# A change to a kernel

A Trainium2 kernel in Tile. Each change is traced through the code before it is run; then its result is given, and at the end why.

## The inputs

From the reference program:

~~~python
kernel_name = 'mk_recurrent_d1_jaxref_r4_5720d6'
~~~

The reference program's inputs, by name, type and shape:

~~~text
L0_attn_x: float32 [2, 2048, 256]
L0_attn_Ws: float32 [16, 256]
L0_attn_bs: float32 [16]
L0_attn_Wi: float32 [16, 256]
L0_attn_bi: float32 [16]
L0_attn_Wo: float32 [256, 16]
L0_attn_bo: float32 [256]
L0_attn_Wg: float32 [256, 256]
L0_attn_bg: float32 [256]
L0_attn_ln_w: float32 [256]
L0_attn_ln_b: float32 [256]
L0_attn_A: float32 [16, 16]
L0_ffn_input_ids: int32 [2, 128]
L0_ffn_gate_w: float32 [16, 256]
L0_ffn_gate_b: float32 [16]
L0_ffn_w13: float32 [16, 256, 256]
L0_ffn_w2: float32 [16, 256, 128]
L0_ffn_w13_s: float32 [256, 256]
L0_ffn_w2_s: float32 [256, 128]
~~~

## The kernel

This version passes the check below. Parts that the changes do not touch are left out, as marked.

~~~python
from contextlib import ExitStack
import concourse.bass as bass
import concourse.tile as tile
from concourse import mybir
from concourse.masks import make_identity, make_upper_triangular
from concourse._compat import with_exitstack
F32 = mybir.dt.float32
F16 = mybir.dt.float16
I32 = mybir.dt.int32
U32 = mybir.dt.uint32
AF = mybir.ActivationFunctionType
ALU = mybir.AluOpType
AX = mybir.AxisListType
LN_EPS = 1e-5
TOPK = 4
# ... lines 16 to 18 left out
def kernel_body(
# ... lines 20 to 22 left out
    WsT: bass.AP,
    bs: bass.AP,
    WiT: bass.AP,
# ... lines 26 to 28 left out
    WgT: bass.AP,
# ... lines 30 to 38 left out
    w2sT: bass.AP,
    out: bass.AP,
):
    nc = tc.nc
    B, S, D = x.shape
    N = AT.shape[0]
    E = gwT.shape[1]
    I = w2T.shape[1]
    P = 128
    NC = D // P
    NG = 4
    J = B * S // (NG * P)
    L = 32
    CH = P * J // L
    T = 2 * P
    PARTS = ((0,), (1, 2), (3,))
    PART = {g: p for p, gs in enumerate(PARTS) for g in gs}
    JT = [len(gs) * J for gs in PARTS]
    RP = [len(gs) * J * P for gs in PARTS]
# ... lines 58 to 64 stand in the diff
    keep = ctx.enter_context(tc.tile_pool(name="keep", bufs=4))
    work = ctx.enter_context(tc.tile_pool(name="work", bufs=2))
    small = ctx.enter_context(tc.tile_pool(name="small", bufs=1))
    ps_gu = ctx.enter_context(tc.tile_pool(name="ps_gu", bufs=2, space=bass.MemoryType.PSUM))
    ps_y = ctx.enter_context(tc.tile_pool(name="ps_y", bufs=2, space=bass.MemoryType.PSUM))
    ps_t = ctx.enter_context(tc.tile_pool(name="ps_t", bufs=2, space=bass.MemoryType.PSUM))
    ps_r = ctx.enter_context(tc.tile_pool(name="ps_r", bufs=1, space=bass.MemoryType.PSUM))
    ps_b = ctx.enter_context(tc.tile_pool(name="ps_b", bufs=1, space=bass.MemoryType.PSUM))
    dram = ctx.enter_context(tc.tile_pool(name="dram", bufs=1, space=bass.MemoryType.DRAM))
    ctx.enter_context(tc.manual_schedule())
    def quarter(t, g):
        half = S // 2
        return t[g // 2, (g % 2) * half : (g % 2 + 1) * half, :].rearrange("(p j) d -> p j d", j=J)
    def rows_of(g):
        return xs[PART[g]].rearrange("(g p j) d -> p g j d", p=P, j=J)[:, PARTS[PART[g]].index(g)]
    xs, ys, scattered = {}, {}, {}
    for h in range(len(PARTS)):
        xs[h] = dram.tile([RP[h], D], F32, tag=f"xs{h}", name=f"xs_{h}")
        ys[h] = dram.tile([TOPK * RP[h] + NT[h] * P, D], F32, tag=f"ys{h}", name=f"ys_{h}")
        scattered[h] = []
    xn = {}
    def load_x(g):
        xn[g] = keep.tile([P, J, D], F32, tag="xn", name=f"xn_{g}", bufs=2)
        for j in range(0, J, 2):
            nc.sync.dma_start(out=xn[g][:, j : j + 2, :], in_=quarter(x, g)[:, j : j + 2, :])
    warm = const.tile([P, 1], F32, name="warm")
# ... lines 91 to 114 stand in the diff
    nc.gpsimd.memset(ones, 1.0)
    iota_i = const.tile([P, E], I32, name="iota_i")
    nc.gpsimd.iota(iota_i, pattern=[[1, E]], base=0, channel_multiplier=0)
    iota_s = const.tile([P, P], F16, name="iota_s")
    nc.gpsimd.iota(iota_s, pattern=[[1, P]], base=0, channel_multiplier=0,
                   allow_small_or_imprecise_dtypes=True)
    val = const.tile([P, JM, TOPK], F32, name="val")
    nc.gpsimd.iota(val, pattern=[[P * J, JM // J], [1, J], [0, TOPK]], base=1,
                   channel_multiplier=J, allow_small_or_imprecise_dtypes=True)
    spare = const.tile([P, NM], F32, name="spare")
    nc.gpsimd.iota(spare, pattern=[[P, NM]], base=0, channel_multiplier=1,
                   allow_small_or_imprecise_dtypes=True)
    kth = const.tile([P, TOPK], F32, name="kth")
    nc.gpsimd.iota(kth, pattern=[[1, TOPK]], base=0, channel_multiplier=0,
                   allow_small_or_imprecise_dtypes=True)
    iota_p = const.tile([P, 1], F32, name="iota_p")
    nc.gpsimd.iota(iota_p, pattern=[[1, 1]], base=0, channel_multiplier=1,
                   allow_small_or_imprecise_dtypes=True)
    before = const.tile([P, P], F32, name="before")
    make_upper_triangular(nc, before, diag=False)
    going = {}
    for n in sorted(set(JT)):
        going[n] = const.tile([P, E, n], F32, name=f"going_{n}")
        nc.gpsimd.memset(going[n], 1.0)
        nc.gpsimd.memset(going[n][:, :, 0:1], 0.0)
    u_tok = const.tile([P, J, NG, 32], F32, name="u_tok")
    nc.gpsimd.memset(u_tok, 0.0)
    nc.gpsimd.memset(u_tok[:, :, :, ONE : ONE + 1], 40.0)
    a_bd = const.tile([P, P], F32, name="a_bd")
    nc.gpsimd.memset(a_bd, 0.0)
    h_in = const.tile([P, CH], F32, name="h_in")
# ... lines 146 to 152 stand in the diff
    w13 = const.tile([P, E, NC, 2 * I], F32, name="w13")
    w2 = const.tile([P, E, D], F32, name="w2")
    wob = const.tile([P, D], F32, name="wob")
    def load_experts():
        for e in range(0, E, 4):
            for c in range(NC):
                nc.sync.dma_start(
                    out=w13[:, e : e + 4, c, :],
                    in_=w13T[e : e + 4, c * P : (c + 1) * P, :].rearrange("e p f -> p e f"),
                )
            nc.sync.dma_start(
                out=w2[:, e : e + 4, :], in_=w2T[e : e + 4].rearrange("e p f -> p e f")
            )
    def load_others():
        nc.sync.dma_start(out=w13s, in_=w13sT.rearrange("(c p) f -> p c f", p=P))
        nc.sync.dma_start(out=w2s, in_=w2sT)
        for g in range(NG):
# ... lines 170 to 203 stand in the diff
        mv = small.tile([P, J, 2], F32, tag="mv", name=f"mv_{g}")
        for j in range(J):
# ... lines 206 to 212 stand in the diff
        rs2[g] = rs[:, 1, :]
        nc.vector.tensor_scalar_add(v[:, 0, :], mv[:, :, 1], LN_EPS)
        nc.vector.reciprocal(t[:, 0, :], v[:, 0, :])
        nc.vector.tensor_mul(v[:, 1, :], t[:, 0, :], mv[:, :, 1])
        nc.vector.tensor_scalar_add(v[:, 1, :], v[:, 1, :], LN_EPS)
        bits = small.tile([P, 2, J], I32, tag="bits", name=f"bits_{g}")
# ... lines 219 to 236 stand in the diff
        for c in range(NC):
            for b in range(2):
# ... lines 239 to 320 stand in the diff
            for jj in range(j, j + 4):
# ... lines 322 to 328 stand in the diff
        for k in range(TOPK):
            nc.vector.tensor_tensor(
# ... lines 331 to 340 stand in the diff
        nc.tensor.matmul(pr[:, 0:E], lhsT=before, rhs=rows, start=True, stop=True)
        nc.tensor.matmul(pr[:, E : 2 * E], lhsT=ones, rhs=rows, start=True, stop=True)
        pos = small.tile([P, E, jt], F32, tag="pos", name=f"pos_{h}")
        nc.vector.tensor_tensor_scan(
# ... lines 345 to 351 stand in the diff
        nt = small.tile([P, E], F32, tag="nt", name=f"nt_{h}")
        nc.vector.tensor_copy(nt, ci)
        end = small.tile([P, 1, E], F32, tag="end", name=f"end_{h}")
        nc.vector.tensor_tensor_scan(end[:, 0, :], ones[:, 0:E], nt, 0.0, ALU.mult, ALU.add)
        off = small.tile([P, E, 1], F32, tag="off", name=f"off_{h}")
        nc.vector.tensor_sub(off[:, :, 0], end[:, 0, :], nt)
        nc.vector.scalar_tensor_tensor(
            off[:, :, 0], off[:, :, 0], float(P), pr[:, 0:E], ALU.mult, ALU.add
        )
# ... lines 361 to 372 stand in the diff
        nc.vector.tensor_copy(slot, sf)
        sa = small.tile([P, jt * TOPK], I32, tag="sa", name=f"sa_{h}")
        nc.vector.tensor_single_scalar(sa, slot, P.bit_length() - 1, op=ALU.logical_shift_right)
        fa = small.tile([P, jt * TOPK], F32, tag="fa", name=f"fa_{h}")
# ... lines 377 to 383 stand in the diff
            hot_b = work.tile([P, TOPK, P], F16, tag="hot_b", name=f"hot_b_{h}_{j}", bufs=3)
            hot_a = work.tile([P, TOPK, ntile], F16, tag="hot_a", name=f"hot_a_{h}_{j}", bufs=3)
            for k in range(TOPK):
                c = j * TOPK + k
                nc.vector.tensor_scalar(
                    hot_b[:, k, :], iota_s, fb[:, c : c + 1], None, ALU.is_equal
                )
                nc.vector.tensor_scalar(
                    hot_a[:, k, :], iota_s[:, 0:ntile], fa[:, c : c + 1], va[:, c : c + 1],
                    ALU.is_equal, ALU.mult,
                )
            for k in range(TOPK):
                nc.tensor.matmul(
# ... lines 397 to 403 stand in the diff
        nc.vector.tensor_scalar(rows_in[h], tok, -1.0, 0.0, ALU.add, ALU.max)
        te = small.tile([P, E], F32, tag="te", name=f"te_{h}")
        nc.vector.tensor_tensor(te, iota_p.broadcast_to([P, E]), end[:, 0, :], ALU.is_ge)
        tf = small.tile([P, 1], F32, tag="tf", name=f"tf_{h}")
        nc.vector.tensor_reduce(tf, te, AX.X, ALU.add)
        pe = ps_t.tile([P, 512], F32, tag="xt", name=f"pe_{h}")
        nc.tensor.matmul(pe[0:1, 0:ntile], lhsT=tf, rhs=ident[:, 0:ntile], start=True, stop=True)
        texp[h] = keep.tile([1, ntile], I32, tag="texp", name=f"texp_{h}")
# ... lines 412 to 418 stand in the diff
            kth.unsqueeze(1).broadcast_to([P, ntile, TOPK]), ALU.is_gt, ALU.mult,
        )
        cho = small.tile([P, ntile], F32, tag="cho", name=f"cho_{h}")
        nc.vector.tensor_reduce(cho, ch, AX.X, ALU.add)
        nc.vector.scalar_tensor_tensor(cho, tok, float(TOPK), cho, ALU.mult, ALU.add)
        free = small.tile([P, ntile], F32, tag="free", name=f"free_{h}")
        nc.vector.tensor_scalar_add(free, spare[:, 0:ntile], float(TOPK * RP[h] + TOPK))
        nc.vector.scalar_tensor_tensor(free, tok, 0.0, free, ALU.is_equal, ALU.mult)
        rows_out[h] = keep.tile([P, ntile], I32, tag="rows_out", name=f"rows_out_{h}", bufs=3)
# ... lines 428 to 444 stand in the diff
    miss = const.tile([P, 1], F32, name="miss")
    n_miss = const.tile([1, 1], I32, name="n_miss")
    per = P // CH
    def at(t, s):
        return t[:, s % J, s // J :: per]
    def run(first):
# ... lines 451 to 457 stand in the diff
                pr, lhsT=a_bd, rhs=(h_in if s == 0 else at(H, s - 1)), start=True, stop=True
            )
# ... lines 460 to 466 stand in the diff
        for g in (1, 3):
            nc.vector.tensor_copy(
                h_in[32 * g : 32 * (g + 1), 0:1], end[32 * (g - 1) : 32 * g, CH - 1 : CH]
            )
    def recurrence():
        for jj in range(0, J, 4):
            pu = ps_t.tile([P, 512], F32, tag="xt", name=f"pu_{jj}")
# ... lines 474 to 484 stand in the diff
        nc.vector.tensor_reduce(miss, ne, AX.X, ALU.add)
# ... lines 486 to 492 stand in the diff
            skip_runtime_bounds_check_because="a count of P * CH comparisons",
        )
        with tc.If(r > 0):
# ... lines 496 to 506 stand in the diff
            skip_runtime_bounds_check_because="a sum of comparisons, at most E - 1",
        )
        return got if isinstance(got, (list, tuple)) else [got]
    def gather(h, t, rows):
        nc.gpsimd.indirect_dma_start(
            out=rows, out_offset=None, in_=xs[h],
            in_offset=bass.IndirectOffsetOnAxis(ap=rows_in[h][:, t : t + 1], axis=0),
        )
    def scatter(h, t, rows):
        ins = nc.gpsimd.indirect_dma_start(
            out=ys[h], out_offset=bass.IndirectOffsetOnAxis(ap=rows_out[h][:, t : t + 1], axis=0),
            in_=rows, in_offset=None,
        )
        tc.declare_no_dep(ins.ins, group=f"scatter{h}", reason="rows differ")
        tc.add_to_no_dep_group(f"scatter{h}", ins.ins)
        scattered[h].append(ins.ins)
    def move_rows(n_out, n_in):
        if 0 <= n_in < len(pairs):
            xrow[n_in] = work.tile([P, 2, D], F32, tag="xrow", name=f"xrow_{n_in}", bufs=4)
        for i in range(2):
            if 0 <= n_out < len(pairs):
                h, t = pairs[n_out]
                scatter(h, t + i, yrow[n_out][:, i, :])
            if 0 <= n_in < len(pairs):
                h, t = pairs[n_in]
                gather(h, t + i, xrow[n_in][:, i, :])
            elif 0 <= n_out < len(pairs):
                nc.gpsimd.memset(tick, 0.0)
    def turn_in(n):
        pt = ps_t.tile([P, NC, 2, P], F32, tag="xt", name=f"xt_{n}")
        for c in range(NC):
            for i in range(2):
                nc.tensor.transpose(pt[:, c, i, :], xrow[n][:, i, c * P : (c + 1) * P], ident)
        xT[n] = work.tile([P, NC, 2, P], F32, tag="xT", name=f"xT_{n}")
        nc.scalar.copy(xT[n], pt)
    def first(n):
        h, t = pairs[n]
        if t % AHEAD == 0:
            m = min(AHEAD, MT[h] - t)
            for i, e in enumerate(experts_of(h, t, m)):
                eid[h, t + i] = e
        gu = ps_gu.tile([P, 2, 2 * I], F32, tag="gu", name=f"gu_{n}")
        for i in range(2):
            for c in range(NC):
                nc.tensor.matmul(
                    gu[:, i, :], lhsT=xT[n][:, c, i, :],
# ... lines 553 to 568 stand in the diff
        for i in range(2):
            nc.tensor.matmul(
                y[:, i, :], lhsT=hid[n][:, i, :], rhs=w2[:, bass.ds(eid[h, t + i], 1), :],
                start=True, stop=True,
            )
        yrow[n] = work.tile([P, 2, D], F32, tag="yrow", name=f"yrow_{n}", bufs=3)
        nc.scalar.copy(yrow[n], y)
    def rest(h):
        r = nc.values_load(
            used[h][0:1, 0:1], min_val=0, max_val=NT[h],
            skip_runtime_bounds_check_because="a sum of tile counts, at most NT",
        )
        with tc.If(r > MT[h]):
            for t in range(MT[h], NT[h]):
                e = experts_of(h, t, 1)[0]
                xr = small.tile([P, D], F32, tag="r_row", name=f"r_row_{h}_{t}")
                gather(h, t, xr)
                pt = ps_r.tile([P, NC, P], F32, tag="rec", name=f"r_xt_{h}_{t}")
                for c in range(NC):
                    nc.tensor.transpose(pt[:, c, :], xr[:, c * P : (c + 1) * P], ident)
                xt = small.tile([P, NC, P], F32, tag="r_t", name=f"r_t_{h}_{t}")
                nc.scalar.copy(xt, pt)
                gu = ps_r.tile([P, 2 * I], F32, tag="rec", name=f"r_gu_{h}_{t}")
                for c in range(NC):
                    nc.tensor.matmul(
                        gu, lhsT=xt[:, c, :], rhs=w13[:, bass.ds(e, 1), c, :],
                        start=(c == 0), stop=(c == NC - 1),
                    )
                hh = small.tile([P, D], F32, tag="r_row", name=f"r_hh_{h}_{t}")
                nc.scalar.activation(hh[:, 0:I], gu[:, 0:I], AF.Silu)
                nc.vector.tensor_mul(hh[:, 0:I], gu[:, I : 2 * I], hh[:, 0:I])
                ph = ps_r.tile([P, P], F32, tag="rec", name=f"r_ph_{h}_{t}")
                nc.tensor.transpose(ph, hh[:, 0:I], ident)
                hT = small.tile([P, NC, P], F32, tag="r_t", name=f"r_hT_{h}_{t}")
                nc.vector.tensor_copy(hT[:, 0, :], ph)
                y = ps_r.tile([P, D], F32, tag="rec", name=f"r_y_{h}_{t}")
                nc.tensor.matmul(
                    y, lhsT=hT[:, 0, :], rhs=w2[:, bass.ds(e, 1), :], start=True, stop=True
                )
# ... lines 608 to 635 stand in the diff
        def load(j):
            y4[j] = work.tile([P, TOPK, D], F32, tag="y4", name=f"y4_{g}_{j}")
            ins = nc.sync.dma_start(
                out=y4[j],
                in_=ys[h][0 : TOPK * RP[h], :].rearrange(
                    "(g p j k) d -> p g j k d", p=P, j=J, k=TOPK
                )[:, gi, j],
            )
            for sins in scattered[h]:
                tc.add_manual_dep(
                    ins.ins, sins.name,
                    mybir.DependencyInfo(mybir.DependencyClass.Sync, mybir.DependencyReason.DATA),
                    reason="all results of the part are scattered",
# ... lines 649 to 655 stand in the diff
            py = ps_y.tile([P, 2, D], F32, tag="y", name=f"ysh_{g}_{j}")
            for b in range(2):
                nc.tensor.matmul(
                    py[:, b, :], lhsT=hhs[g][:, (j + b) * P : (j + b + 1) * P], rhs=w2s,
# ... lines 660 to 683 stand in the diff
    def all_of(part):
        for _ in part:
# ... lines 686 to 751 stand in the diff
    import numpy as _np
    import concourse.bacc as _bacc
    import concourse.tile as _tile
    from concourse import mybir as _mybir
    from concourse.bass_utils import run_bass_kernel_spmd as _run
    def arr(name):
        return _np.asarray(inputs[name])
    laid = {
        "x": arr("L0_attn_x"),
        "WsT": arr("L0_attn_Ws").T,
        "bs": arr("L0_attn_bs")[None, :],
        "WiT": arr("L0_attn_Wi").T,
        "bi": arr("L0_attn_bi")[None, :],
        "WoT": arr("L0_attn_Wo").T,
        "bo": arr("L0_attn_bo")[None, :],
        "WgT": arr("L0_attn_Wg").T,
        "bg": arr("L0_attn_bg")[None, :],
        "ln_w": arr("L0_attn_ln_w")[:, None],
        "ln_b": arr("L0_attn_ln_b")[:, None],
        "AT": arr("L0_attn_A").T,
        "gwT": arr("L0_ffn_gate_w").T,
# ... lines 773 to 775 left out
        "w13sT": arr("L0_ffn_w13_s").T,
        "w2sT": arr("L0_ffn_w2_s").T,
# ... lines 778 to 784 left out
    for i, (shape, dtype) in enumerate(_OUTS):
# ... lines 786 to 792 left out
~~~

## The check

Each version is built for the chip and then run in the instruction-level simulator with its race detector on. The run must end, and the outputs must be finite and agree with the reference within bounds. A version can fail by a data race, a semaphore race, a deadlock, NaN or inf, wrong values, a read of memory that it has not written, or a refusal by the build. The simulator fills memory that was never written with NaN and refuses most reads of bytes that still belong to an earlier tile. Tile gives a tile its slot at its first write; tiles of one tag take their slots in the order in which the code first writes them, while other ready work may be reordered; a deadlock over slots is found when the kernel is built.

## Change 1, to the kernel above

~~~diff
--- before.py
+++ after.py
@@ -58,7 +58,6 @@
     NT = [jt * TOPK + E for jt in JT]
     MT = [40, 74, 40]
     JM, NM = max(JT), max(NT)
-    CAT = D + E + N
     ONE = N
     assert B == 2 and NC == 2 and I == P and J == 8 and N == 16 and max(RP) <= 2048
     const = ctx.enter_context(tc.tile_pool(name="const", bufs=1))
@@ -91,24 +90,26 @@
     nc.vector.memset(warm, 0.0)
     nc.scalar.activation(warm, warm, AF.Silu)
     load_x(0)
-    raw = work.tile([P, NC, CAT], F32, tag="yt", name="raw")
     gw = const.tile([P, NC, E], F32, name="gw")
     nc.scalar.dma_start(out=gw, in_=gwT.rearrange("(c p) e -> p c e", p=P))
     gbb = const.tile([P, E], F32, name="gbb")
     nc.scalar.dma_start(out=gbb, in_=gb.broadcast_to([P, E]))
-    load_x(1)
     lnw = const.tile([P, NC, 1], F32, name="lnw")
     nc.scalar.dma_start(out=lnw, in_=ln_w.rearrange("(c p) o -> p c o", p=P))
+    wsw = const.tile([P, NC, N], F32, name="wsw")
+    nc.scalar.dma_start(out=wsw, in_=WsT.rearrange("(c p) n -> p c n", p=P))
+    wiw = const.tile([P, NC, N], F32, name="wiw")
+    nc.scalar.dma_start(out=wiw, in_=WiT.rearrange("(c p) n -> p c n", p=P))
+    load_x(1)
     lnb = const.tile([P, NC, 1], F32, name="lnb")
     nc.scalar.dma_start(out=lnb, in_=ln_b.rearrange("(c p) o -> p c o", p=P))
-    nc.scalar.dma_start(out=raw[:, :, 0:D], in_=WgT.rearrange("(c p) e -> p c e", p=P))
-    nc.scalar.dma_start(out=raw[:, :, D + E : CAT], in_=WsT.rearrange("(c p) n -> p c n", p=P))
-    wiw = const.tile([P, NC, N], F32, name="wiw")
-    nc.scalar.dma_start(out=wiw, in_=WiT.rearrange("(c p) n -> p c n", p=P))
+    wg = const.tile([P, NC, D], F32, name="wg")
+    nc.scalar.dma_start(out=wg, in_=WgT.rearrange("(c p) e -> p c e", p=P))
     brow = const.tile([1, D + 2 * N], F32, name="brow")
     nc.scalar.dma_start(out=brow[:, 0:D], in_=bg)
     nc.scalar.dma_start(out=brow[:, D : D + N], in_=bs)
     nc.scalar.dma_start(out=brow[:, D + N : D + 2 * N], in_=bi)
+    gin = const.tile([P, NC, E + N], F32, name="gin")
     ident = const.tile([P, P], F32, name="ident")
     make_identity(nc, ident)
     ones = const.tile([P, P], F32, name="ones")
@@ -146,7 +147,6 @@
     nc.gpsimd.memset(h_in, 0.0)
     tick = const.tile([1, 1], F32, name="tick")
     iota = const.tile([P, 1, E], F32, name="iota")
-    wcat = const.tile([P, NC, CAT], F32, name="wcat")
     bcat = const.tile([P, D + N], F32, name="bcat")
     w13s = const.tile([P, NC, 2 * I], F32, name="w13s")
     w2s = const.tile([P, D], F32, name="w2s")
@@ -170,34 +170,33 @@
             nc.sync.dma_start(out=a_bd[32 * g : 32 * g + N, 32 * g : 32 * g + N], in_=AT)
             nc.sync.dma_start(out=wob[32 * g : 32 * g + N, :], in_=WoT)
             nc.sync.dma_start(out=wob[32 * g + ONE : 32 * g + ONE + 1, :], in_=bo)
+    def input_weights():
+        nc.vector.tensor_copy(gin[:, :, 0:E], gw)
+        nc.vector.tensor_add(wsw, wsw, wiw)
+        for c in range(NC):
+            nc.vector.tensor_scalar_mul(gin[:, c, E : E + N], wsw[:, c, :], lnw[:, c, :])
     def weights():
-        nc.vector.tensor_add(raw[:, :, D + E : CAT], raw[:, :, D + E : CAT], wiw)
         nc.vector.tensor_add(brow[:, D : D + N], brow[:, D : D + N], brow[:, D + N : D + 2 * N])
-        yield
-        for c in range(NC):
-            nc.vector.tensor_scalar_mul(wcat[:, c, 0:D], raw[:, c, 0:D], lnw[:, c, :])
-            nc.vector.tensor_copy(wcat[:, c, D : D + E], gw[:, c, :])
-            nc.vector.tensor_scalar_mul(
-                wcat[:, c, D + E : CAT], raw[:, c, D + E : CAT], lnw[:, c, :]
-            )
-            yield
-        lnb_r = work.tile([P, NC, P], F32, tag="yrow", name="lnb_r", bufs=3)
+        lnb_r = work.tile([P, NC, P], F32, tag="xm", name="lnb_r")
         for c in range(NC):
             nc.vector.tensor_scalar_mul(lnb_r[:, c, :], ones, lnb[:, c, :])
-        yield
+        yield 0.6
         pb = ps_t.tile([P, 512], F32, tag="xt", name="pb")
-        for lo, w, at in ((0, D, 0), (D + E, N, D)):
+        for rhs, w, at in ((wg, D, 0), (wsw, N, D)):
             for c in range(NC):
                 nc.tensor.matmul(
-                    pb[:, at : at + w], lhsT=lnb_r[:, c, :], rhs=raw[:, c, lo : lo + w],
+                    pb[:, at : at + w], lhsT=lnb_r[:, c, :], rhs=rhs[:, c, :],
                     start=(c == 0), stop=False,
                 )
             nc.tensor.matmul(
                 pb[:, at : at + w], lhsT=ones[0:1, :], rhs=brow[:, at : at + w],
                 start=False, stop=True,
             )
+        yield 1.2
         nc.vector.tensor_copy(bcat, pb[:, 0 : D + N])
-        yield
+        for c in range(NC):
+            nc.vector.tensor_scalar_mul(wg[:, c, :], wg[:, c, :], lnw[:, c, :])
+        yield 1.0
     gate, hhs, sc, rs2, xnT = {}, {}, {}, {}, {}
     def norms(g):
         st = small.tile([P, J, 6], F32, tag="st", name=f"st_{g}")
@@ -206,7 +205,7 @@
             nc.vector.bn_stats(st[:, j, :], xn[g][:, j, :])
             nc.vector.bn_aggr(mv[:, j, :], st[:, j, :])
             if j % 2:
-                yield
+                yield 1.1
         v = small.tile([P, 2, J], F32, tag="v", name=f"v_{g}")
         t = small.tile([P, 2, J], F32, tag="t", name=f"t_{g}")
         rs = small.tile([P, 2, J], F32, tag="rs", name=f"rs_{g}", bufs=4)
@@ -219,18 +218,19 @@
         nc.vector.tensor_single_scalar(bits, v.bitcast(I32), 1, op=ALU.logical_shift_right)
         nc.vector.tensor_scalar(rs.bitcast(I32), bits, -1.0, RSQRT_GUESS, ALU.mult, ALU.add)
         for _ in range(3):
+            yield 0.4
             nc.vector.tensor_mul(t, v, rs)
             nc.vector.tensor_mul(t, t, rs)
             nc.vector.tensor_scalar(t, t, -0.5, 1.5, ALU.mult, ALU.add)
             nc.vector.tensor_mul(rs, rs, t)
-        yield
+        yield 0.4
         for j in range(J):
             nc.vector.tensor_scalar(
                 xn[g][:, j, :], xn[g][:, j, :], mv[:, j, 0:1], rs[:, 0, j : j + 1],
                 ALU.subtract, ALU.mult,
             )
             if j % 2:
-                yield
+                yield 0.7
         nc.sync.dma_start(out=rows_of(g), in_=xn[g])
     def turn_x(g, jj):
         pt = ps_t.tile([P, NC, T], F32, tag="xt", name=f"pt_{g}_{jj}")
@@ -239,82 +239,100 @@
                 nc.tensor.transpose(
                     pt[:, c, b * P : (b + 1) * P], xn[g][:, jj + b, c * P : (c + 1) * P], ident
                 )
-        xnT[g, jj] = work.tile([P, NC, T], F32, tag="xnT", name=f"xnT_{g}_{jj}", bufs=4)
+        xnT[g, jj] = work.tile([P, NC, T], F32, tag="xnT", name=f"xnT_{g}_{jj}")
         nc.scalar.copy(xnT[g, jj], pt)
     def scores_of(g):
         h, r = PART[g], PARTS[PART[g]].index(g) * J
         if r == 0:
             sc[h] = small.tile([P, JT[h], E], F32, tag="sc", name=f"sc_{h}")
         return sc[h][:, r : r + J, :]
-    def router_first(g):
-        pg = ps_b.tile([P, J, E], F32, tag="tab", name=f"pg_{g}")
+    us = {}
+    def front(g):
+        pg = ps_b.tile([P, J, E + N], F32, tag="tab", name=f"pg_{g}")
         turn_x(g, 0)
+        yield 0.5
         for jj in range(0, J, 2):
             if jj + 2 < J:
                 turn_x(g, jj + 2)
+                yield 0.5
             for b in range(2):
                 for c in range(NC):
                     nc.tensor.matmul(
                         pg[:, jj + b, :], lhsT=xnT[g, jj][:, c, b * P : (b + 1) * P],
-                        rhs=gw[:, c, :], start=(c == 0), stop=(c == NC - 1),
+                        rhs=gin[:, c, :], start=(c == 0), stop=(c == NC - 1),
                     )
-        nc.scalar.activation(scores_of(g), pg, AF.Tanh, scale=0.5)
-    def project(g, scores):
+            yield 0.4
+        nc.scalar.activation(scores_of(g), pg[:, :, 0:E], AF.Tanh, scale=0.5)
+        us[g] = small.tile([P, J, N], F32, tag="us", name=f"us_{g}", bufs=2)
+        nc.scalar.copy(us[g], pg[:, :, E : E + N])
+        yield 0.2
+    def inputs(g):
+        nc.vector.tensor_mul(us[g], us[g], rs2[g].unsqueeze(2).broadcast_to([P, J, N]))
+        nc.vector.tensor_add(
+            u_tok[:, :, g, 0:N], us[g], bcat[:, D : D + N].unsqueeze(1).broadcast_to([P, J, N])
+        )
+        yield 0.5
+    def project(g):
         gate[g] = keep.tile([P, J, D], F32, tag="gate", name=f"gate_{g}")
         hhs[g] = keep.tile([P, J * P], F32, tag="hhs", name=f"hhs_{g}")
-        sm = small.tile([P, J, E + N], F32, tag="sm", name=f"sm_{g}")
-        if scores:
-            turn_x(g, 0)
-            yield
-        for jj in range(0, J, 2):
-            if scores and jj + 2 < J:
-                turn_x(g, jj + 2)
-                yield
-            xT = xnT[g, jj]
+        rows, xT = {}, {}
+        def load(j):
+            rows[j] = work.tile([P, 2, D], F32, tag="xm", name=f"xp_{g}_{j}")
+            nc.sync.dma_start(out=rows[j], in_=rows_of(g)[:, j : j + 2, :])
+        def turned(j):
+            pt = ps_t.tile([P, NC, T], F32, tag="xt", name=f"pp_{g}_{j}")
+            for c in range(NC):
+                for b in range(2):
+                    nc.tensor.transpose(
+                        pt[:, c, b * P : (b + 1) * P], rows[j][:, b, c * P : (c + 1) * P], ident
+                    )
+            xT[j] = work.tile([P, NC, T], F32, tag="xnT", name=f"xpT_{g}_{j}")
+            nc.scalar.copy(xT[j], pt)
+        load(0)
+        load(2)
+        yield 0.1
+        turned(0)
+        yield 0.6
+        for j in range(0, J, 2):
+            pc = ps_y.tile([P, 2, D], F32, tag="y", name=f"pc_{g}_{j}")
             for b in range(2):
-                pc = ps_y.tile([P, 512], F32, tag="y", name=f"pc_{g}_{jj}_{b}")
                 for c in range(NC):
                     nc.tensor.matmul(
-                        pc[:, 0:CAT], lhsT=xT[:, c, b * P : (b + 1) * P], rhs=wcat[:, c, :],
+                        pc[:, b, :], lhsT=xT[j][:, c, b * P : (b + 1) * P], rhs=wg[:, c, :],
                         start=(c == 0), stop=(c == NC - 1),
                     )
-                nc.scalar.copy(sm[:, jj + b, :], pc[:, D:CAT])
+                yield 0.9
+            for b in range(2):
                 nc.vector.scalar_tensor_tensor(
-                    gate[g][:, jj + b, :], pc[:, 0:D], rs2[g][:, jj + b : jj + b + 1],
+                    gate[g][:, j + b, :], pc[:, b, :], rs2[g][:, j + b : j + b + 1],
                     bcat[:, 0:D], ALU.mult, ALU.add,
                 )
-                yield
-            gu = ps_gu.tile([P, 2, T], F32, tag="gu", name=f"gus_{g}_{jj}")
+            gu = ps_gu.tile([P, 2, T], F32, tag="gu", name=f"gus_{g}_{j}")
             for i in range(2):
                 for c in range(NC):
                     nc.tensor.matmul(
-                        gu[:, i, :], lhsT=w13s[:, c, i * I : (i + 1) * I], rhs=xT[:, c, :],
+                        gu[:, i, :], lhsT=w13s[:, c, i * I : (i + 1) * I], rhs=xT[j][:, c, :],
                         start=(c == 0), stop=(c == NC - 1),
                     )
-            hh = hhs[g][:, jj * P : (jj + 2) * P]
+                yield 0.9
+            nc.scalar.activation(gate[g][:, j : j + 2, :], gate[g][:, j : j + 2, :], AF.Tanh, scale=0.5)
+            hh = hhs[g][:, j * P : (j + 2) * P]
             nc.scalar.activation(hh, gu[:, 0, :], AF.Silu)
+            if j + 2 < J:
+                turned(j + 2)
+                if j + 4 < J:
+                    load(j + 4)
+            yield 0.5
             nc.vector.tensor_mul(hh, gu[:, 1, :], hh)
-            yield
-        if scores:
-            nc.scalar.activation(scores_of(g), sm[:, :, 0:E], AF.Tanh, scale=0.5)
-        us = small.tile([P, J, N], F32, tag="us", name=f"us_{g}")
-        nc.vector.tensor_mul(us, sm[:, :, E : E + N], rs2[g].unsqueeze(2).broadcast_to([P, J, N]))
-        nc.vector.tensor_add(
-            u_tok[:, :, g, 0:N], us, bcat[:, D : D + N].unsqueeze(1).broadcast_to([P, J, N])
-        )
-        yield
-        for j in range(0, J, 4):
-            nc.scalar.activation(
-                gate[g][:, j : j + 4, :], gate[g][:, j : j + 4, :], AF.Tanh, scale=0.5
-            )
-            yield
+            yield 0.3
     wk, texp, used, rows_in, rows_out = {}, {}, {}, {}, {}
+    routed = set()
     def route(h):
         s, jt, ntile = sc[h], JT[h], NT[h]
         nc.vector.tensor_scalar(s, s, 0.5, 0.5, ALU.mult, ALU.add)
         bia = small.tile([P, jt, E], F32, tag="bia", name=f"bia_{h}")
         nc.vector.tensor_add(bia, s, gbb.unsqueeze(1).broadcast_to([P, jt, E]))
-        yield
+        yield 0.05 * jt
         m8 = small.tile([P, jt, 8], F32, tag="m8", name=f"m8_{h}")
         i8 = small.tile([P, jt, 8], U32, tag="i8", name=f"i8_{h}")
         for j in range(0, jt, 4):
@@ -322,7 +340,7 @@
                 nc.vector.max(m8[:, jj, :], bia[:, jj, :])
             for jj in range(j, j + 4):
                 nc.vector.max_index(i8[:, jj, :], m8[:, jj, :], bia[:, jj, :])
-            yield
+            yield 1.0
         f8 = small.tile([P, jt, 8, 1], F32, tag="f8", name=f"f8_{h}")
         nc.vector.tensor_copy(f8[:, :, :, 0], i8)
         oh = work.tile([P, jt, TOPK, E], F32, tag="y4", name=f"oh_{h}")
@@ -331,10 +349,11 @@
                 oh[:, :, k, :], f8[:, :, k, :].broadcast_to([P, jt, E]),
                 iota.broadcast_to([P, jt, E]), ALU.is_equal,
             )
-        yield
+            if k % 2:
+                yield 0.05 * jt
         mask = small.tile([P, E, jt], F32, tag="mask", name=f"mask_{h}")
         nc.vector.tensor_reduce(mask, oh.rearrange("p j k e -> p e j k"), AX.X, ALU.add)
-        yield
+        yield 0.07 * jt
         rows = small.tile([P, E], F32, tag="rows", name=f"rows_{h}")
         nc.vector.tensor_reduce(rows, mask, AX.X, ALU.add)
         pr = ps_t.tile([P, 512], F32, tag="xt", name=f"pr_{h}")
@@ -345,7 +364,6 @@
             pos.rearrange("p e j -> p (e j)"), going[jt].rearrange("p e j -> p (e j)"),
             mask.rearrange("p e j -> p (e j)"), 0.0, ALU.mult, ALU.add,
         )
-        yield
         ci = small.tile([P, E], I32, tag="ci", name=f"ci_{h}")
         nc.vector.tensor_scalar_add(ci, pr[:, E : 2 * E], float(P - 1))
         nc.vector.tensor_single_scalar(ci, ci, P.bit_length() - 1, op=ALU.logical_shift_right)
@@ -361,12 +379,12 @@
         nc.vector.scalar_tensor_tensor(
             pos, pos, -1.0, off.broadcast_to([P, E, jt]), ALU.add, ALU.add
         )
-        yield
+        yield 2.0
         tmp = work.tile([P, jt, TOPK, E], F32, tag="y4", name=f"tmp_{h}")
         nc.vector.tensor_mul(
             tmp, oh, pos.rearrange("p e j -> p j e").unsqueeze(2).broadcast_to([P, jt, TOPK, E])
         )
-        yield
+        yield 0.07 * jt
         sf = small.tile([P, jt * TOPK], F32, tag="sf", name=f"sf_{h}")
         nc.vector.tensor_reduce(sf.rearrange("p (j k) -> p j k", k=TOPK), tmp, AX.X, ALU.add)
         slot = small.tile([P, jt * TOPK], I32, tag="slot", name=f"slot_{h}")
@@ -377,7 +395,7 @@
         nc.vector.tensor_copy(fa, sa)
         fb = small.tile([P, jt * TOPK], F32, tag="fb", name=f"fb_{h}")
         nc.vector.scalar_tensor_tensor(fb, fa, -float(P), sf, ALU.mult, ALU.add)
-        yield
+        yield 0.1 * jt
         ptab = ps_b.tile([P, TOPK, ntile], F32, tag="tab", name=f"ptab_{h}")
         va = val.rearrange("p j k -> p (j k)")
         for j in range(jt):
@@ -397,7 +415,7 @@
                     ptab[:, k, :], lhsT=hot_b[:, k, :], rhs=hot_a[:, k, :],
                     start=(j == 0 and k == 0), stop=(j == jt - 1 and k == TOPK - 1),
                 )
-            yield
+            yield 1.4
         tok = small.tile([P, ntile], F32, tag="tok", name=f"tok_{h}")
         nc.vector.tensor_reduce(tok, ptab.rearrange("p k t -> p t k"), AX.X, ALU.add)
         rows_in[h] = keep.tile([P, ntile], I32, tag="rows_in", name=f"rows_in_{h}", bufs=3)
@@ -412,7 +430,7 @@
         nc.vector.tensor_scalar_min(texp[h], pe[0:1, 0:ntile], float(E - 1))
         used[h] = keep.tile([1, 1], I32, tag="used", name=f"used_{h}")
         nc.vector.tensor_copy(used[h], end[0:1, 0, E - 1 : E])
-        yield
+        yield 1.0
         ch = small.tile([P, ntile, TOPK], F32, tag="ch", name=f"ch_{h}")
         nc.vector.scalar_tensor_tensor(
             ch, ptab.rearrange("p k t -> p t k"), 0.0,
@@ -428,17 +446,18 @@
         nc.vector.scalar_tensor_tensor(
             rows_out[h], cho, -float(TOPK), free, ALU.add, ALU.add
         )
-        yield
+        routed.add(h)
+        yield 1.5
         wk[h] = keep.tile([P, jt, TOPK], F32, tag="wk", name=f"wk_{h}")
         nc.vector.tensor_mul(tmp, oh, s.unsqueeze(2).broadcast_to([P, jt, TOPK, E]))
-        yield
+        yield 0.07 * jt
         nc.vector.tensor_reduce(wk[h], tmp, AX.X, ALU.add)
         den = small.tile([P, jt], F32, tag="den", name=f"den_{h}")
         nc.vector.tensor_reduce(den, wk[h], AX.X, ALU.add)
         nc.vector.reciprocal(den, den)
         nc.vector.tensor_scalar_mul(den, den, ROUTE_SCALE)
         nc.vector.tensor_mul(wk[h], wk[h], den.unsqueeze(2).broadcast_to([P, jt, TOPK]))
-        yield
+        yield 0.07 * jt + 0.4
     U = u_tok.rearrange("p j g n -> p j (g n)")
     H = const.tile([P, J, P], F32, name="H")
     end1 = const.tile([P, CH], F32, name="end1")
@@ -451,7 +470,7 @@
         for s in range(L):
             if first and s == 0:
                 nc.scalar.activation(at(H, 0), at(U, 0), AF.Tanh)
-                yield
+                yield 1.0
                 continue
             pr = ps_r.tile([P, CH], F32, tag="rec", name="pr")
             nc.tensor.matmul(
@@ -460,7 +479,7 @@
             hs = small.tile([P, CH], F32, tag="hs", name="hs", bufs=2)
             nc.vector.tensor_add(hs, pr, at(U, s))
             nc.scalar.activation(at(H, s), hs, AF.Tanh)
-            yield
+            yield 1.0
     def hand_on():
         end = at(H, L - 1)
         nc.vector.tensor_copy(h_in[:, 1:CH], end[:, 0 : CH - 1])
@@ -474,11 +493,11 @@
             for j in range(jj, jj + 4):
                 nc.tensor.transpose(pu[:, (j - jj) * P : (j - jj + 1) * P], U[:, j, :], ident)
             nc.vector.tensor_copy(U[:, jj : jj + 4, :], pu.rearrange("p (j t) -> p j t", j=4))
-            yield
+            yield 1.0
         yield from run(True)
         hand_on()
         nc.vector.tensor_copy(end1, at(H, L - 1))
-        yield
+        yield 1.0
         yield from run(False)
         ne = small.tile([P, CH], F32, tag="ne", name="ne")
         nc.vector.tensor_tensor(ne, end1, at(H, L - 1), ALU.not_equal)
@@ -486,7 +505,7 @@
         pn = ps_r.tile([P, CH], F32, tag="rec", name="pn")
         nc.tensor.matmul(pn[0:1, 0:1], lhsT=miss, rhs=ones[:, 0:1], start=True, stop=True)
         nc.vector.tensor_copy(n_miss, pn[0:1, 0:1])
-        yield
+        yield 1.0
     def general():
         r = nc.values_load(
             n_miss[0:1, 0:1], min_val=0, max_val=P * CH,
@@ -496,11 +515,11 @@
             with tc.For_i(0, 2 * CH, 1):
                 hand_on()
                 all_of(run(False))
-        yield
+        yield 1.0
     PE = [mybir.EngineType.PE]
     AHEAD = 8
     pairs = [(h, t) for h in range(len(PARTS)) for t in range(0, MT[h], 2)]
-    eid, xrow, xT, hid, yrow = {}, {}, {}, {}, {}
+    eid, xrow, xT, gus, hid, yrow = {}, {}, {}, {}, {}, {}
     def experts_of(h, t, n):
         _, got = nc.values_load_multi_w_load_instructions(
             texp[h][0:1, t : t + n], engines=PE, min_val=0, max_val=E - 1,
@@ -553,16 +572,17 @@
                     rhs=w13[:, bass.ds(eid[h, t + i], 1), c, :],
                     start=(c == 0), stop=(c == NC - 1),
                 )
-        hh = work.tile([P, 2, I], F32, tag="hh", name=f"hh_{n}")
-        nc.scalar.activation(hh, gu[:, :, 0:I], AF.Silu)
-        nc.vector.tensor_mul(hh, gu[:, :, I : 2 * I], hh)
-        hid[n] = hh
+        hid[n] = work.tile([P, 2, I], F32, tag="hh", name=f"hh_{n}")
+        nc.scalar.activation(hid[n], gu[:, :, 0:I], AF.Silu)
+        gus[n] = gu
+    def times(n):
+        nc.vector.tensor_mul(hid[n], gus[n][:, :, I : 2 * I], hid[n])
     def turn(n):
         ph = ps_t.tile([P, 2, P], F32, tag="xt", name=f"ph_{n}")
         for i in range(2):
             nc.tensor.transpose(ph[:, i, :], hid[n][:, i, :], ident)
         hid[n] = work.tile([P, 2, P], F32, tag="hT", name=f"hT_{n}")
-        nc.vector.tensor_copy(hid[n], ph)
+        nc.scalar.copy(hid[n], ph)
     def second(n):
         h, t = pairs[n]
         y = ps_y.tile([P, 2, D], F32, tag="y", name=f"y_{n}")
@@ -608,28 +628,30 @@
                 yr = small.tile([P, D], F32, tag="r_row", name=f"r_yr_{h}_{t}")
                 nc.vector.tensor_copy(yr, y)
                 scatter(h, t, yr)
-        yield
+        yield 1.0
     def gated(g):
         xm = {}
         def load(j):
             xm[j] = work.tile([P, 2, D], F32, tag="xm", name=f"xm_{g}_{j}")
             nc.sync.dma_start(out=xm[j], in_=rows_of(g)[:, j : j + 2, :])
         load(0)
-        yield
+        load(2)
+        yield 0.1
         for j in range(0, J, 2):
-            if j + 2 < J:
-                load(j + 2)
             po = ps_y.tile([P, 2, D], F32, tag="y", name=f"po_{g}_{j}")
             for b in range(2):
                 nc.tensor.matmul(
                     po[:, b, :], lhsT=H[32 * g : 32 * g + ONE + 1, j + b, :],
                     rhs=wob[32 * g : 32 * g + ONE + 1, :], start=True, stop=True,
                 )
+            yield 0.9
             o = gate[g][:, j : j + 2, :]
             nc.vector.scalar_tensor_tensor(o, o, 1.0, po, ALU.add, ALU.mult)
-            yield
+            yield 0.8
             nc.vector.scalar_tensor_tensor(o, o, 0.5, xm[j], ALU.mult, ALU.add)
-            yield
+            if j + 4 < J:
+                load(j + 4)
+            yield 0.8
     def finish(g):
         h, gi = PART[g], PARTS[PART[g]].index(g)
         y4, xr = {}, {}
@@ -649,7 +671,7 @@
                 )
         load(0)
         load(1)
-        yield
+        yield 0.1
         for j in range(0, J, 2):
             xr = work.tile([P, 2, D], F32, tag="xr", name=f"xr_{g}_{j}")
             nc.sync.dma_start(out=xr, in_=quarter(x, g)[:, j : j + 2, :])
@@ -660,24 +682,24 @@
                     start=True, stop=True,
                 )
             yt = work.tile([P, 2, D], F32, tag="yt", name=f"yt_{g}_{j}")
-            for b in range(2):
-                jt = gi * J + j + b
-                for k in range(TOPK):
+            yield 0.9
+            for k in range(TOPK):
+                for b in range(2):
                     nc.vector.scalar_tensor_tensor(
-                        yt[:, b, :], y4[j + b][:, k, :], wk[h][:, jt, k : k + 1],
+                        yt[:, b, :], y4[j + b][:, k, :], wk[h][:, gi * J + j + b, k : k + 1],
                         py[:, b, :] if k == 0 else yt[:, b, :], ALU.mult, ALU.add,
                     )
-                    if k == 1:
-                        yield
+                if k < TOPK - 1:
+                    yield 1.0
+            for b in range(2):
                 if j + b + 2 < J:
                     load(j + b + 2)
-                yield
             nc.scalar.activation(yt, yt, AF.Silu)
-            yield
+            yield 1.0
             nc.vector.tensor_mul(yt, gate[g][:, j : j + 2, :], yt)
             nc.vector.tensor_add(xr, yt, xr)
             nc.sync.dma_start(out=quarter(out, g)[:, j : j + 2, :], in_=xr)
-            yield
+            yield 1.2
     def chain(*parts):
         for part in parts:
             yield from part
@@ -686,66 +708,71 @@
             pass
     nc.vector.tensor_copy(iota[:, 0, :], iota_i)
     all_of(norms(0))
+    input_weights()
     load_experts()
     load_others()
-    router_first(0)
+    all_of(front(0))
     all_of(route(0))
-    GAPS = 4
     LEAD = 3
+    LAG = 5
     starts = [sum(MT[:h]) // 2 for h in range(len(PARTS))]
-    def steps(part):
-        part = iter(part)
-        def step():
-            for _ in part:
-                return True
-            return False
-        return step
-    done = set()
+    now = [-1]
+    done = {""}
     def mark(name):
         done.add(name)
         return
         yield
-    def after(name, n_slot=None):
-        while not (name in done if n_slot is None else now[0] >= n_slot):
-            yield
-    now = [0]
     def load_next(g):
         load_x(g)
         return
         yield
-    lanes = [
-        steps(chain(
-            weights(), project(0, False), load_next(2), norms(1), project(1, True), load_next(3),
-            norms(2), project(2, True), route(1), norms(3), project(3, True), mark("u"),
-            route(2), mark("routed"), after("rec"),
-            gated(0), rest(0), finish(0), gated(1), gated(2), gated(3),
-            after("", starts[2] + 5), rest(1), finish(1), finish(2),
-        )),
-        steps(chain(after("u"), recurrence(), general(), mark("rec"))),
-    ]
-    due = {starts[1] - LEAD: "part 1", starts[2] - LEAD: "part 2"}
-    def gap(times=1):
-        for _ in range(times):
-            for lane in lanes:
-                lane()
+    def after(name, slot=0):
+        while name not in done or now[0] < slot:
+            yield None
+    class Lane:
+        def __init__(self, pace, *parts):
+            self.part, self.pace, self.credit, self.over = chain(*parts), pace, 0.0, False
+        def gap(self):
+            self.credit = min(self.credit + self.pace, 2.5)
+            while self.credit > 0 and not self.over:
+                weight = next(self.part, "over")
+                if weight == "over":
+                    self.over = True
+                elif weight is None:
+                    break
+                else:
+                    self.credit -= weight
+    routing = Lane(
+        1.0, norms(1), front(1), load_next(3), norms(2), front(2), route(1), mark("1"),
+        weights(), norms(3), front(3), inputs(0), inputs(1), inputs(2), inputs(3), mark("u"),
+        route(2),
+    )
+    filling = Lane(
+        0.5, after("1"), project(0), project(1), project(2), project(3), after("rec"),
+        gated(0), rest(0), finish(0), gated(1), gated(2), gated(3),
+        after("", starts[2] + LAG + 2), rest(1), finish(1), finish(2),
+    )
+    stepping = Lane(1.0, after("u"), recurrence(), general(), mark("rec"))
+    lanes = [routing, filling, stepping]
+    load_x(2)
     for n in range(LEAD):
         move_rows(-1, n)
-    for n in range(len(pairs) + 4):
+    for n in range(len(pairs) + LAG):
         now[0] = n
-        n_in = n + LEAD
-        if n_in < len(pairs):
-            h, t = pairs[n_in]
-            while h not in rows_out:
-                lanes[0]()
-        move_rows(n - 4, n_in)
-        for lag, stage in enumerate((turn_in, first, turn, second)):
-            if 0 <= n - lag < len(pairs):
-                stage(n - lag)
-            gap()
-            if n < starts[1] - LEAD or lag % 2:
-                gap()
-    while lanes[0]():
-        pass
+        while n + LEAD < len(pairs) and pairs[n + LEAD][0] not in routed:
+            routing.gap()
+        move_rows(n - LAG, n + LEAD)
+        for lag, stages in enumerate(((turn_in,), (first,), (turn, times), (second,))):
+            for stage in stages:
+                m = n - lag + (stage == times)
+                if 0 <= m < len(pairs):
+                    stage(m)
+            for lane in lanes:
+                lane.gap()
+    while not filling.over:
+        now[0] += 1
+        for lane in lanes:
+            lane.gap()
     all_of(chain(rest(2), finish(3)))
 _OUTS = [((2, 2048, 256), "float32")]
 def kernel(**inputs):
~~~

### Trace

1. Hunks in order. Sizes: D = 256, J = 8, NC = 2, N = 16, T = 256; E = `gwT.shape[1]` = 16, from `L0_ffn_gate_w` [16, 256].
- `CAT`, `raw`, `wcat` removed; const tiles `wsw`, `wg`, `gin` added.
- `input_weights` is new; `weights` reads `wg` and `wsw`, scales `wg` in place; `lnb_r` moves to tag "xm".
- Yields gain weights.
- "xnT" falls from 4 slots to the pool's 2.
- `front`, `inputs` and a new `project` appear; `pg` widens to E+N columns; `us` gets `bufs=2`.
- `route` gains `routed`.
- `first` is split, with `times`; `turn` copies on ScalarE.
- `gated` and `finish` reorder loads and loops.
- Three lanes, `LAG = 5`, `load_x(2)` ahead of the loop.

2. Tag "us". The write is in `front`: `us[g] = small.tile([P, J, N], F32, tag="us", name=f"us_{g}", bufs=2)` followed by `nc.scalar.copy(us[g], pg[:, :, E : E + N])`. The only reads are in `inputs`: `nc.vector.tensor_mul(us[g], us[g], ...)` and the `tensor_add` into `u_tok`. The old code wrote and consumed `us` inside one `project` call. The new order is `all_of(front(0))`, then the routing lane: `norms(1), front(1), load_next(3), norms(2), front(2), route(1), mark("1"), weights(), norms(3), front(3), inputs(0), ...`.
- `front(0)`: `us_0` takes slot 0.
- `front(1)`: `us_1` takes slot 1.
- `front(2)`: `us_2` needs a slot; both holders have their readers still ahead.
- `front(3)`: `us_3` needs one too, with `inputs(0)` only after it.

Four tiles are live at once in code order against two slots. The copy into `us_2` has to wait for the release of `us_0` or `us_1`, that is for `inputs(0)` or `inputs(1)`.

3. Can `inputs(0)` be moved ahead of the copy into `us_2`? Its `tensor_add` reads `bcat[:, D : D + N]`, written only by `nc.vector.tensor_copy(bcat, pb[:, 0 : D + N])` in `weights`. That needs `pb = ps_t.tile([P, 512], F32, tag="xt", name="pb")`. Tiles of a tag are first written in code order, so `pb` comes after every earlier "xt" tile. Among those is `pe_1` of `route(1)`, whose matmul takes `lhsT=tf`. `tf` derives from `te`, then `end`, `nt`, `ci` and `pr_1`. The matmuls into `pr_1` read `rows`, reduced from `mask`, from `oh`, from `i8`, from `bia`, from `s = sc[1]`. This chain needs both halves of `sc[1]`, which the activations of `front(1)` and `front(2)` write before the `us` copy. Up to here nothing needs `us_2`, so this chain alone leaves the question open.

4. The "tab" slot. `ps_b` has `bufs=1`. `pg_2` holds it until its last reader, which is the stalled copy into `us_2`. The next "tab" tile is `ptab_1` of `route(1)`, so its matmuls cannot start. `hot_a` and `hot_b` have 3 slots each and fill up at j = 2, since their readers are those matmuls. `pe_1` itself depends on `end`, not on `ptab_1`, so data alone does not tie `pe_1` to the stall. With code order kept per engine, the "xt" order does, and step 5 follows it.

5. The "xt" order up to `pb`. Between the issue of `front(2)` and of `weights`, the main loop issues many `turn_in` and `turn` tiles of tag "xt". The weights of `route(1)` with jt = 16 add to about 0.8 + 4 + 1.6 + 1.1 + 2 + 1.1 + 1.6 + 22.4 + 1 + 1.5 + 2.6, roughly 40 gaps, or 10 trips at four gaps each. `norms(1)`, `front(1)`, `norms(2)`, `front(2)` cost about 2 × (8.8 + 3.8) = 25 gaps, some 6 trips. `routed.add(1)` therefore falls near n = 15 or 16, and `weights` starts near n = 16 or 17; `pb` is written one yield later. The "xt" tiles before `pb` belong to part 0 pairs (n < 20), and need no `rows_in[1]`. They pass through ScalarE: `nc.scalar.copy(xT[n], pt)`, the Silu of `first`, the copy of `turn`. The kernel is under `tc.manual_schedule()`, whose definition is not printed. The Trainium skill, "PSUM — Partial Sum Buffer", states that the ScalarE and VectorE queues are strict FIFO. With code order kept per engine, the copy into `us_2` stands on ScalarE ahead of the copies that free "xt" slots. Two more "xt" tiles fill the pool, `pb` gets no slot, `bcat` is not written, `inputs(0)` never runs and `us_0` is never freed. VectorE closes the cycle independently: `inputs(0)` stands behind `route(1)`'s reduce of `ptab_1`, which needs the "tab" slot of `pg_2`.

6. Does free reordering break the cycle? `pb`'s matmuls read `lnb_r`, first tile of tag "xm", which needs only `ones` and `lnb`. Its "xt" predecessors need `sc[1]` and part 0 data. A scheduler that hoists work past the stalled copy could reach `pb`, `bcat`, `inputs(0)`, and free slot 0. With `manual_schedule` entered and the lanes weighting yields to place instructions in order, the printed code points to code order. This is the one uncertainty in the finding.

7. PSUM space. `pg` is J × (E+N) × 4 bytes: 8 × 32 × 4 = 1024, within one 2 KiB bank. `pc` `[P, 2, 256]` is 2048 bytes. The groups in `pg`, `pc` and `pb` each finish before the next `start=True` in that bank, and cleared bits leave data intact. Eight banks remain in use.

8. New names. `gin` is fully written by `input_weights` before `front(0)`. `wsw` holds the unscaled sum, as `raw` did for the bias matmul. `wg` is read for `pb` before the in-place scale. `project(0)` reads `wg` and `bcat` after `mark("1")`: the filling lane at pace 0.5 spends 0.1, 0.6 and then issues its first `pc` matmul. In the gap of the mark, routing runs `weights` to 0.6 or 1.8 of cost; filling holds credit 2.5 from `after`, and issues `load`, `turned(0)` and both `pc` groups (0.1 + 0.6 + 0.9 + 0.9), before the scale of `wg` is issued. Those matmuls would read unscaled `wg`, a wrong-value fault, with a `bcat` read close behind. This is met only at run time.

9. "xn", 2 slots: `load_x(2)` needs `xn_0`, whose readers `norms(0)` and `front(0)` precede it; `load_next(3)` follows `front(1)`. Both close. "xnT" with 2 slots is shared by `front(3)` and `project`, where three tiles can be wanted at once, a further slot-cycle candidate later in order.

10. `times`: m = n − 2 + 1 = n − 1, after `first(n − 1)` in the same trip; `turn(n − 2)` reads `hid` multiplied one trip earlier. "yrow", 3 slots: written at trip m+3, scattered at m+5 ahead of `second(m+2)`, so three suffice.

11. Weighing. The slot cycle on "us", four live tiles in two slots with the freeing reads behind the blocked write, arises at `front(2)` and is found at build, ahead of the unscaled `wg` read of step 8. The forecast is a deadlock reported when the kernel is built.

Verdict before the run: it deadlocks (chance of passing: 3 in 100).

### Result

The version deadlocked.

~~~text
DeadlockException: Deadlock detected!
Tile us_2_957 (needed by I-958, InstTensorCopy from kernel.py::267) is waiting for a slot of tag 'us' of pool 'small' (bufs=2); all of that tag's slots are held by us_0_300, us_1_723.
Tile ph_5_1034 (needed by I-1035, InstMatmult from kernel.py::583) is waiting for a slot of tag 'xt' of pool 'ps_t' (bufs=2); all of that tag's slots are held by ph_4_962, xt_7_1004.
If the tiles on a line above must be live at the same time, raise bufs= for their tag or give some of them another tag.
  line 815, in kernel: with _tile.TileContext(nc) as tc:
~~~

## Trying a fix

Steps 2 to 5 found this: us_2 (I-958) waits while us_0_300 and us_1_723 hold both slots, and ph_4_962 and xt_7_1004 back up behind it. Four slots are needed to hold us_0 to us_3 at once. Step 8's read of unscaled wg is mended by placing mark("1") after weights().

~~~diff
--- before.py
+++ after.py
@@ -264,5 +264,5 @@
             yield 0.4
         nc.scalar.activation(scores_of(g), pg[:, :, 0:E], AF.Tanh, scale=0.5)
-        us[g] = small.tile([P, J, N], F32, tag="us", name=f"us_{g}", bufs=2)
+        us[g] = small.tile([P, J, N], F32, tag="us", name=f"us_{g}", bufs=4)
         nc.scalar.copy(us[g], pg[:, :, E : E + N])
         yield 0.2
@@ -744,6 +744,6 @@
                     self.credit -= weight
     routing = Lane(
-        1.0, norms(1), front(1), load_next(3), norms(2), front(2), route(1), mark("1"),
-        weights(), norms(3), front(3), inputs(0), inputs(1), inputs(2), inputs(3), mark("u"),
+        1.0, norms(1), front(1), load_next(3), norms(2), front(2), route(1), weights(),
+        mark("1"), norms(3), front(3), inputs(0), inputs(1), inputs(2), inputs(3), mark("u"),
         route(2),
     )
~~~

Four slots hold us_0 to us_3 until inputs reads them, costing 1024 more bytes per partition, against 4096 that xnT gave up. project(0) now starts after bcat is written and wg scaled. The remaining risk is the xnT tag, shared by front(3) and project(0): in lane order each needed release is issued before the next dependent matmul, so a pass is likely. Interleavings of the other PSUM tags remain untested. Chance of passing: 80 in 100.

The patched version passed the check.

The run confirms that the patched version builds and passes; it was not run on a chip. Four "us" slots cure the cycle in this issue order. No run tried three slots, so the try's "Four slots are needed" rests on the count in issue order. Moving `mark("1")` cures a hazard read from the code, though no run tested it alone. Given up are 1024 bytes per partition and the overlap of `weights()` with `project(0)`. The "xnT" tag kept two slots and passed.

## Why change 1 failed

A write that finds no free slot waits for the last use of an earlier tile of its tag, and the build deadlocks when that use cannot run until the write has run. Four "us" tiles are written before `inputs(0)` reads the first. The copy into `us_2` stands on ScalarE ahead of the copies that would free `ph_4` and `xt_7`, so the "xt" tiles that come before `pb` get no slot, and `inputs(0)` needs `bcat`, which is copied from `pb`. Before the change, `us` was written and consumed inside one `project` call, so no later tile of the tag could come between the write and the read.

On a chip. The build stops while the instructions are being ordered, so no program exists and nothing reaches a chip.

The trace in hindsight. Step 2 decided it: four live "us" tiles, two slots. The message's second line bears out step 5's "Two more "xt" tiles fill the pool", and the build's refusal settles the doubt in step 6, which rested on the unprinted `manual_schedule`.

One statement in step 5 is false: the "xt" tiles before `pb` "belong to part 0 pairs". `pr_1` and `pe_1` of `route(1)` also precede it.

Step 8's second fault follows from the code and was never reported by a run, since the deadlock stopped the build first. The patched version lacks it, because `weights()` precedes `mark("1")`. Step 9's doubt over "xnT" did not come about: the patched version keeps its two slots, shared by `front(3)` and `project`, and passes.

To carry over. When a change splits a tile's write and its last read into separate stages, count in issue order how many tiles of that tag are written before the first one is last read. Where that count exceeds `bufs`, ask whether the read that frees a slot can still run while the blocked write waits. If it cannot, the build deadlocks.
